# A change to a kernel

A Trainium2 kernel in raw Bass. Each change is traced through the code before it is run; then its result is given, and at the end why.

## The inputs

The reference program's inputs, by name, type and shape:

~~~text
x: float32 [8, 128, 256]
ctx_2048: float32 [8, 128, 256]
L0_attn_W_in: float32 [768, 256]
L0_attn_b_in: float32 [768]
L0_attn_W_out: float32 [256, 256]
L0_attn_b_out: float32 [256]
L0_xattn_W_fc: float32 [256, 256]
L0_xattn_b_fc: float32 [256]
L0_xattn_W_q: float32 [256, 256]
L0_xattn_b_q: float32 [256]
L0_xattn_W_k: float32 [256, 256]
L0_xattn_b_k: float32 [256]
L0_xattn_W_v: float32 [256, 256, 1, 1]
L0_xattn_b_v: float32 [256]
L0_ffn_gate_weight: float32 [64, 256]
L0_ffn_gate_up_weights: float32 [64, 256, 192]
L0_ffn_down_weights: float32 [64, 96, 256]
L1_attn_Wq: float32 [256, 256]
L1_attn_bq: float32 [256]
L1_attn_Wk: float32 [256, 256]
L1_attn_bk: float32 [256]
L1_attn_Wv: float32 [256, 256]
L1_attn_bv: float32 [256]
L1_attn_Wg: float32 [256, 256]
L1_attn_bg: float32 [256]
L1_attn_Wo: float32 [256, 256]
L1_attn_bo: float32 [256]
L1_xattn_Wq: float32 [512, 256]
L1_xattn_Wk: float32 [256, 64]
L1_xattn_Wv: float32 [256, 64]
L1_xattn_Wsk: float32 [256, 64]
L1_xattn_Wsv: float32 [256, 64]
L1_xattn_Wo: float32 [256, 256]
L1_ffn_router_weight: float32 [8, 256]
L1_ffn_gate_up_proj: float32 [8, 352, 256]
L1_ffn_down_proj: float32 [8, 256, 176]
L1_ffn_sh_gate_w: float32 [704, 256]
L1_ffn_sh_up_w: float32 [704, 256]
L1_ffn_sh_down_w: float32 [256, 704]
L1_ffn_shared_gate_w: float32 [1, 256]
~~~

## The kernel

This version passes the check below. Parts that the changes do not touch are left out, as marked.

~~~python
from contextlib import ExitStack
import numpy as np
import concourse.bass as bass
from concourse import mybir
F32 = mybir.dt.float32
F32R = mybir.dt.float32r
BF16 = mybir.dt.bfloat16
ALU = mybir.AluOpType
ACT = mybir.ActivationFunctionType
AX = mybir.AxisListType
P = 128
B = 8
T = B * P
D = 256
C = D // P
VW = 32
DH0, H0 = 16, 16
DH1, KV1, G1 = 8, 8, 4
HALF = 512
# ... lines 20 to 30 left out
def build(nc, a, out):
    ctx = ExitStack()
    with ctx:
        def sb(name, shape, dt=F32):
            return ctx.enter_context(nc.sbuf_tensor(name, shape, dt))
        sems = {}
        def S(name):
            if name not in sems:
                sems[name] = ctx.enter_context(nc.semaphore(name))
            return sems[name]
        loads = {}
        def const(layer, name, dt=F32):
            src = a[name]
# ... lines 44 to 48 left out
        def weight(layer, name):
            src = a[f"{layer}_{name}"]
# ... lines 51 to 59 left out
        W = {}
        XT = const("A", "x_t")
        hmask = const("A", "head_mask")
        causal = const("A2", "causal_bf16", BF16)
        ident16 = const("A2", "ident_bf16", BF16)
        ident = const("A2", "ident")
        X = const("A2", "x_rows")
        CTXT = const("B", "ctx_t")
# ... lines 68 to 75 left out
        assert filled["DE"] <= arena.shape[1]
        loads["D"].append((braw, a["D_brow"]))
# ... lines 78 to 89 stand in the diff
        vE = [sb(f"vE{u}", [P, 3 * KV1 * VW]) for u in range(3)]
        mcol = [sb(f"mcol{u}", [P, 32]) for u in range(2)]
# ... lines 92 to 95 left out
        pT = [sb(f"pT{u}", [P, 1024]) for u in range(2)]
        mx = [sb(f"mx{u}", [P, 8]) for u in range(2)]
        for u in range(2):
            loads["A"].append((v[u], a["A_ones_v"]))
        v3 = [x[:, :].rearrange("p (h w) -> p h w", w=VW)[:, :, 0:DH0] for x in v]
        oT = sb("oT", [P, 2, HALF])
# ... lines 102 to 108 stand in the diff
        agg = [sb(f"agg{u}", [P, 2]) for u in range(2)]
        newton8 = sb("newton8", [P, 5, 8])
        stats8 = sb("stats8", [P, B, 6])
        agg8 = sb("agg8", [P, B, 2])
# ... lines 113 to 119 stand in the diff
        rn = pT[0][:, 0:512]
        re = pT[0][:, 512:1024]
        f = [sb(f"f{u}", [P, 2 * D]) for u in range(2)]
        eg = [supT[u][:, :, :].rearrange("p c q -> p (c q)") for u in range(2)]
# ... lines 124 to 150 left out
        NW = 4
# ... lines 152 to 159 left out
        zero16 = sb("zero16", [P, HALF], BF16)
        ysb = e
        zsb = pT
# ... lines 163 to 169 stand in the diff
        Y = ps[:, 0:4, :]
        GU = [[ps[:, 4 + 2 * t + s, :] for s in range(2)] for t in range(2)]
        def tok(b):
            return bass.ds(b * P, P)
        def bc(ap, axis, n):
            x = ap.unsqueeze(axis)
# ... lines 176 to 188 stand in the diff
            return (L == "F") * per_block * BLOCKS["C"] + n
        EARLY = 5
        BEFORE = {"B": "A", "C": "B", "D": "C", "E": "D", "F": "E"}
        NEXT_IS_MOE = ("B", "E")
        def loaded(eng, layer):
            eng.wait_ge(S(f"{layer}_loaded"), 16 * len(loads[layer]))
        def settle(eng):
            eng.sem_inc(S("settled"), 1)
        def before_done(eng, L):
# ... lines 198 to 226 stand in the diff
            return n if 0 <= n < B else None
# ... lines 228 to 234 left out
        def moe_loads(sp, L):
# ... lines 236 to 238 left out
            def token_weights(x, k):
                runs = P // RUN[L]
                src = combine[L][bass.ds(x * runs, runs)]
                sp.dma_start(wbc[k][:, :], bc(src, 1, RUN[L])).then_inc(S(f"m_t{k}"), 16)
# ... lines 243 to 264 left out
            if L == "C":
                for M in ("D", "E"):
                    for t, src in loads[M]:
                        sp.dma_start(t[tuple(slice(None) for _ in t.shape)], src).then_inc(S(f"{M}_loaded"), 16)
            def refill(j, k):
                done = (j - 1) * (2 * NW) + 2 * k + 2
                sp.wait_ge(S("m_wl"), nm(L, 2, done))
                settle(sp)
                weights(j * NW + k, k)
                sp.wait_ge(S("m_a2"), nm(L, 2, done))
# ... lines 275 to 279 left out
            for k in range(BLOCKS[L] % NW):
# ... lines 281 to 296 stand in the diff
            load_weights("A")
            load_weights("A2")
            load_weights("B")
            moe_loads(sp, "C")
            def spread_queries(b):
                for t in range(2):
                    if b > 0:
                        sp.wait_ge(S("E_qma") if t else S("E_qm"), 4 * b if t else 2 * b)
                    for n, part, have in ((0, qh, "E_qh"), (2, qh, "E_qh"), (1, ql, "E_ql")):
                        sp.wait_ge(S(have), b + 1)
# ... lines 307 to 340 left out
            for h in range(2):
                sp.wait_ge(S("xn"), nb("F", 4 * h + 4))
# ... lines 343 to 345 left out
        def pe_T(pe, dst, w, src):
            for c in range(C):
                for k in range(C):
                    mm = pe.matmul(dst[:, c * P:(c + 1) * P], w[:, k, c * P:(c + 1) * P], src[:, k, :],
                                   start=(k == 0), stop=(k == C - 1))
            return mm
        def pe_rows(pe, dst, w, src):
# ... lines 353 to 482 stand in the diff
                if b > 0:
                    pe.wait_ge(S("D_rb"), 2 * b)
                    pe.wait_ge(S("D_ra"), b)
                    pe.wait_ge(S("D_v"), b)
                for n, w in enumerate(("wqk", "wgv")):
                    pe.matmul(ps[:, n, :], ones33[:, :], brow[:, n * HALF:(n + 1) * HALF], start=True, stop=False)
                    for k in range(C):
                        mm = pe.matmul(ps[:, n, :], XT[:, k, tok(b)], W["D", w][:, k, :], start=False, stop=(k == C - 1))
                    mm.then_inc(S("D_qkps" if n == 0 else "D_gvps"), 1)
            def sums(b):
# ... lines 493 to 502 left out
                for n, rows in enumerate((P // 2, P)):
                    for c in range(C):
                        for r in range(2):
                            k0, v0 = D + c * P + r * 64, c * D + r * P
                            mm = pe.matmul(ps[64 * r:64 * r + 64, 3, (n * C + c) * P:(n * C + c + 1) * P],
                                           f[u][0:rows, k0:k0 + 64], v[u][0:rows, v0:v0 + P], start=True, stop=True,
                                           tile_position=(0, 64 * r), skip_group_check=True)
# ... lines 510 to 543 left out
            def out_T(b):
                pe.wait_ge(S("E_an"), 2 * b + 2)
                for k in range(C):
                    mm = pe.transpose(MB[:, k * P:(k + 1) * P], an[:, k * P:(k + 1) * P], ident[:, :])
                mm.then_inc(S("E_atr"), 1)
            def out_project(b):
                pe.wait_ge(S("E_at"), b + 1)
                pe_rows(pe, MB[:, D:2 * D], W["E", "wo"], aT).then_inc(S("y"), 1)
            def x_T(b):
                pe.wait_ge(S("xn"), nb("E", b + 1))
                for k in range(C):
                    mm = pe.transpose(MB[:, k * P:(k + 1) * P], X[:, b, k * P:(k + 1) * P], ident[:, :])
                mm.then_inc(S("xtr"), 1)
# ... lines 557 to 677 left out
            def out_rows(b, r):
                pe.wait_ge(S("E_ot"), 2 * b + r + 1)
                if r == 0:
                    pe.wait_ge(S("xt"), nb("E", b + 1))
                else:
                    pe.wait_ge(S("E_an"), 2 * b + 1)
                for j in range(G1):
                    mm = pe.transpose(MB[:, j * P:(j + 1) * P], oT[:, r, (j % 2 * 2 + j // 2) * P:(j % 2 * 2 + j // 2 + 1) * P], ident[:, :])
                mm.then_inc(S("E_otr"), 1)
# ... lines 687 to 747 left out
        def pe_logits(pe, L, batches):
            w = 16 if L == "E" else E0
            for b in batches:
                pe.wait_ge(S("xt"), nb(L, b + 2))
                for c in range(C):
                    mm = pe.matmul(ps[:, 0, b * w:(b + 1) * w], XT[:, c, b * P:(b + 1) * P], W[L, "wr"][:, c, :],
                                   start=(c == 0), stop=(c == C - 1))
                mm.then_inc(S(f"{L}_lgps"), 1)
# ... lines 756 to 763 left out
        def pe_moe(pe, L):
# ... lines 765 to 806 left out
            for b in range(B):
                if b % 4 == 0:
                    pe.wait_ge(S("m_yt"), (L == "F") * 2 * C + b // 2 + 2)
# ... lines 810 to 813 left out
            if L == "C":
                for b in range(B):
                    pe.wait_ge(S("xn"), nb(L, b + 1))
                    for c in range(C):
                        mm = pe.transpose(ps[:, 2 * c + b // 4, (b % 4) * P:(b % 4 + 1) * P],
                                          X[:, b, c * P:(c + 1) * P], ident[:, :])
# ... lines 820 to 827 stand in the diff
            pe_moe(pe, "F")
        def act_x(act, L, b, bank):
# ... lines 830 to 889 stand in the diff
                act.wait_ge(S("D_gvps"), b + 1)
# ... lines 891 to 893 left out
                act.activation(eg[b % 2][:, :], ps[:, 1, 0:D], ACT.Exp, scale=-1.0).then_inc(S("D_eg"), 1)
                act.activation(v3[b % 2], ps[:, 1, D:2 * D].rearrange("p (h w) -> p h w", w=DH0), ACT.Copy)\
                   .then_inc(S("D_v"), 1)
            def exponentials(b):
# ... lines 898 to 900 left out
                act.activation(rn[:, :], rr[:, :], ACT.Relu, scale=-1.0).then_inc(S("D_rn"), 1)
                act.wait_ge(S("D_rn"), b + 1)
                act.activation(re[:, :], rn[:, :], ACT.Exp, scale=-1.0).then_inc(S("D_re"), 1)
# ... lines 904 to 924 left out
            def out_T(b):
                act.wait_ge(S("E_atr"), b + 1)
                act.activation(aT[:, :, :].rearrange("p c q -> p (c q)"), MB[:, 0:D], ACT.Copy)\
                   .then_inc(S("E_at"), 1)
# ... lines 929 to 959 left out
            def exps(b, k):
                n = b * STEPS + k
                act.wait_ge(S("E_sts"), n + 1)
                if n >= 8:
                    act.wait_ge(S("E_pv"), (n - 8) // 6 + 1)
                act.activation(PRING[n % 8], TRING[n % 3], ACT.Exp, scale=scale).then_inc(S("E_exp"), 1)
            def outputs(b, r):
                act.wait_ge(S("E_pv"), 2 * b + r + 1)
                if b > 0:
                    act.wait_ge(S("E_otr"), 2 * b - 1 + r)
                act.activation(oT[:, r, :].rearrange("p (x h q) -> p h x q", x=4, h=2),
                               OBK.rearrange("p (h x q) -> p h x q", x=4, h=2), ACT.Copy).then_inc(S("E_ot"), 1)
# ... lines 972 to 1043 left out
        def act_moe(act, L):
# ... lines 1045 to 1065 left out
            if L == "C":
                for h in range(2):
                    act.wait_ge(S("xtr"), nb(L, 4 * h + 4))
                    for c in range(C):
                        act.activation(XT[:, c, h * HALF:(h + 1) * HALF], ps[:, 2 * c + h, :], ACT.Copy)\
# ... lines 1071 to 1077 stand in the diff
            act_router(act, "E")
            act_moe(act, "F")
        def dve_stats(dve, L, b, u):
            dve.wait_ge(S("z"), nb(L, b + 2))
            dve.bn_stats(stats[:, :], z[u][:, :]).then_inc(S("stats"), 1)
# ... lines 1083 to 1157 stand in the diff
                rb3 = rb[:, :].rearrange("p (n two) -> p n two", two=2)
                dve.wait_ge(S("D_qkps"), b + 1)
                dve.tensor_tensor(ra[:, :], ps[:, 0, :], W["D", "cos"][:, :], ALU.mult).then_inc(S("D_ra"), 1)
                dve.tensor_tensor(rb3[:, :, 0], qk3[:, :, 1], W["D", "sin_lo"][:, :], ALU.mult).then_inc(S("D_rb"), 1)
                dve.tensor_tensor(rb3[:, :, 1], qk3[:, :, 0], W["D", "sin_hi"][:, :], ALU.mult).then_inc(S("D_rb"), 1)
# ... lines 1163 to 1166 left out
                dve.tensor_tensor(rr[:, :], ra[:, :], rb[:, :], ALU.add).then_inc(S("D_rr"), 1)
# ... lines 1168 to 1195 left out
            def residual(b):
                dve.wait_ge(S("y"), nb("E", b + 1))
                dve.tensor_tensor(z[b % 2][:, :], MB[:, D:2 * D], X[:, b, :], ALU.add).then_inc(S("z"), 1)
                dve_stats(dve, "E", b, b % 2)
            def normalized(L, b):
                u = b % 2
                dve.wait_ge(S("rstd"), nb(L, b + 1))
                dve.tensor_scalar(X[:, b, :], z[u][:, :], agg[u][:, 0:1], rstd[u][:, :], ALU.subtract, ALU.mult)\
                    .then_inc(S("xn"), 1)
# ... lines 1205 to 1359 left out
        def dve_moe(dve, L):
# ... lines 1361 to 1382 left out
            for h in range(2):
# ... lines 1384 to 1391 left out
                for b in range(4 * h, 4 * h + 4):
                    dve.wait_ge(S("stats"), nb(L, b + 1))
                    dve.bn_aggr(agg8[:, b, :], stats8[:, b, :]).then_inc(S("agg"), 1)
            for b in range(B):
                dve.wait_ge(S("agg"), nb(L, b + 1))
                dve.wait_ge(S("rstd"), nb(L, b // 4 * 4 + 4))
                dve.tensor_scalar(X[:, b, :], zsb[b // 4][:, (b % 4) * D:(b % 4 + 1) * D], agg8[:, b, 0:1],
                                  rstd8[:, b:b + 1], ALU.subtract, ALU.mult).then_inc(S("xn"), 1)
# ... lines 1400 to 1406 stand in the diff
            dve_router(dve, "E")
            dve_moe(dve, "F")
        def newton(pool, L, b, n, var, tmp, y):
            st = S("newton")
            v_, p_, t0, t1, t2 = (tmp[:, k] for k in range(5))
# ... lines 1412 to 1420 left out
            then(pool.tensor_scalar(t2, t1, -0.5, 1.5, ALU.mult, ALU.add), 5)
            pool.tensor_tensor(y, t2, p_, ALU.mult).then_inc(S("rstd"), n)
        def pool_rstd(pool, L, b, u):
# ... lines 1424 to 1468 stand in the diff
                    pool.dma_start(shared[u][96:KR, :], a["E_qrow"].bitcast(F32R)).then_inc(S("alibi_rows"), 16)
                    for t in range(2):
# ... lines 1471 to 1493 left out
        def pool_moe(pool, L):
# ... lines 1495 to 1524 left out
            for h in range(2):
# ... lines 1526 to 1539 stand in the diff
def constants():
    def bf16(x):
        return (np.ascontiguousarray(x, np.float32).view(np.uint32) >> 16).astype(np.uint16)
# ... lines 1543 to 1549 stand in the diff
        return np.where((delta >= 0) & (delta < width), np.float32(0), big)
    early, late, every = np.arange(64), 64 + np.arange(64), np.arange(P)
# ... lines 1552 to 1560 left out
    def ones_col(heads, at):
        row = np.zeros((heads, VW), np.float32)
# ... lines 1563 to 1577 left out
    for row in (-slope[:, None] * pos, slope[:, None] + 0 * pos):
        row = row.astype(np.float32).reshape(KV1, 2, 2, 2, 64).transpose(0, 3, 2, 1, 4).reshape(-1)
# ... lines 1580 to 1600 left out
        head, (e, u), tail = w.shape[:at], w.shape[at:at + 2], w.shape[at + 2:]
# ... lines 1602 to 1604 left out
        nb = BLOCKS[layer]
# ... lines 1606 to 1628 left out
    turn = np.arange(D).reshape(2, 2, 64).transpose(1, 0, 2).reshape(-1)
# ... lines 1630 to 1656 left out
~~~

## The check

Each version is built for the chip and then run in the instruction-level simulator with its race detector on. The run must end, and the outputs must be finite and agree with the reference within bounds. A version can fail by a data race, a semaphore race, a deadlock, NaN or inf, wrong values, a read of memory that it has not written, or a refusal by the build. The simulator fills memory that was never written with NaN and refuses most reads of bytes that still belong to an earlier tile. The race detector takes semaphore waits and drains, with what follows from them, as order. Queue order serves between TensorE's matmuls and transposes, except in the row-tile case below; on another engine it does not order a compute instruction's write after an earlier compute instruction's read, whatever the distance. It also counts as data races, when nothing orders them, two engines on one PSUM bank and 32-partition quadrant, reads included; two matmuls from different row tiles of one tiling mode into one bank and quadrant; and two Pool instructions in which different Q7 cores both read or both write the same 16 partitions, the cores being counted from each operand's start partition. A wait on an engine's compute instruction covers its earlier compute instructions. Most reads of SBUF or PSUM bytes last written under another tensor's name are refused, padding included.

## Change 1, to the kernel above

~~~diff
--- before.py
+++ after.py
@@ -78,12 +78,12 @@
         gmask = const("E", "group_mask")
         smask = [const("E", f"smask{h}_bf16", BF16) for h in range(2)]
         tmask = [const("E", f"tmask{h}_bf16", BF16) for h in range(2)]
-        xs = [sb(f"xs{u}", [P, C, P]) for u in range(2)]
-        cs = [sb(f"cs{u}", [P, C, P]) for u in range(2)]
-        refT = [sb(f"refT{u}", [P, C, P]) for u in range(2)]
+        refT = [sb(f"refT{u}", [P, C, P]) for u in range(3)]
         supT = [sb(f"supT{u}", [P, C, P]) for u in range(2)]
         qT = [sb(f"qT{u}", [P, C, P]) for u in range(2)]
         kbd = [sb(f"kbd{u}", [P, C, 8, P]) for u in range(2)]
+        k2 = [m[:, 0, 0:2 * C, :].rearrange("p (c s) k -> p c s k", c=C) for m in kbd]
+        bk2 = [sb(f"bk2{L}", [P, C, 2]) for L in "AB"]
         shared = [sb(f"shared{u}", [P, KV1 * G1 * P], F32R) for u in range(3)]
         qm = [m[:, :].rearrange("p (g h q) -> p g h q", g=KV1, h=2) for m in shared]
         kT = [[sb(f"kT{u}{t}", [P, 2 * P], F32R) for t in range(2)] for u in range(3)]
@@ -102,7 +102,7 @@
         rden = sb("rden", [P, 2, 16])
         an = sb("an", [P, D])
         aT = sb("aT", [P, C, P])
-        xb = sb("xb", [P, D])
+        xb = [sb(f"xb{u}", [P, D]) for u in range(2)]
         z1 = sb("zsum", [P, D])
         z = [sb(f"z{u}", [P, D]) for u in range(2)]
         stats = sb("stats", [P, 6])
@@ -113,7 +113,6 @@
         rstd8 = sb("rstd8", [P, B])
         rstd = [sb(f"rstd{u}", [P, 1]) for u in range(2)]
         minus_half = sb("minus_half", [P, 4])
-        xn = [sb(f"xn{u}", [P, D]) for u in range(2)]
         ra = e[0][:, 512:1024]
         rb = e[1][:, 0:512]
         rr = e[1][:, 512:1024]
@@ -163,7 +162,7 @@
         combine = {L: nc.dram_tensor(f"combine_{L}", [BLOCKS[L] * P // RUN[L], T], F32).ap() for L in "CF"}
         shared_row = nc.dram_tensor("shared_row", [1, T], F32).ap()
         ps = ctx.enter_context(nc.psum_tensor("ps", [P, 8, HALF], F32))
-        SLOT = [ps[:, 2 * s:2 * s + 2, :] for s in range(2)]
+        SC = ps[:, 0:4, :].rearrange("p r (c s k) -> p r c s k", c=C, s=2)
         PT = [ps[:, 4 + s, :] for s in range(2)]
         OB = ps[:, 6, :]
         MB = ps[:, 7, :]
@@ -176,13 +175,9 @@
             shape = list(x.shape)
             shape[axis] = n
             return x.to_broadcast(shape)
-        ATTN = ("A", "B", "D", "E")
-        UNITS = {"A": 2, "B": 2}
         ORDER = "ABCDEF"
         def nb(L, n):
             return ORDER.index(L) * B + n
-        def nu(L, n):
-            return sum(UNITS[M] * B for M in ORDER[:ORDER.index(L)] if M in UNITS) + n
         def nh(L, n):
             return (L == "F") * 2 * BLOCKS["C"] + n
         def nm(L, per_block, n):
@@ -198,29 +193,11 @@
             if L in BEFORE:
                 p = BEFORE[L]
                 eng.wait_ge(S("xt"), nb(L, 1))
-                if L == "F":
-                    eng.wait_ge(S("xn"), nb("F", 0))
-                else:
-                    eng.wait_ge(S("xrow"), nb(L, 2))
+                eng.wait_ge(S("xn"), nb(L, 0))
                 if p in NEXT_IS_MOE:
                     eng.wait_ge(S(f"{p}_cT"), 2 if p == "B" else 1)
-        def two_layers(eng, part, turn_L, turn_M, L, M):
-            def turn(fn, x, i, s, *have):
-                fn(s, *((x, i - k) if h else None for k, h in enumerate(have)))
-            def loop(fn, x):
-                with eng.Fori(0, B // 2 - 1) as j:
-                    turn(fn, x, j * 2 + 2, 0, True, True, True)
-                    turn(fn, x, j * 2 + 3, 1, True, True, True)
-            x = part(eng, L)
-            turn(turn_L, x, 0, 0, True, False, False)
-            turn(turn_L, x, 1, 1, True, True, False)
-            loop(turn_L, x)
-            y = part(eng, M)
-            turn_L(0, (y, 0), (x, B - 1), (x, B - 2))
-            turn_M(1, (y, 1), (y, 0), (x, B - 1))
-            loop(turn_M, y)
-            turn(turn_M, y, B, 0, False, True, True)
-            turn(turn_M, y, B + 1, 1, False, False, True)
+        def item(t):
+            return ("A", t) if 0 <= t < B else ("B", t - B) if B <= t < 2 * B else (None, None)
         def first(i):
             return isinstance(i, int) and i == 0
         def at(n):
@@ -281,16 +258,8 @@
                 refill(BLOCKS[L] // NW, k)
         @block.sync
         def _(sp):
-            sp.sem_inc(S("sub"), 2)
             sp.sem_inc(S("z"), 1)
-            sp.sem_inc(S("trb"), 2)
-            sp.sem_inc(S("pca"), 1)
-            sp.sem_inc(S("pcb"), 1)
-            sp.sem_inc(S("pv"), 2)
             sp.sem_inc(S("xt"), 1)
-            sp.sem_inc(S("xrow"), 2)
-            for L in "AB":
-                sp.sem_inc(S(f"{L}_vps"), 2)
             def load_weights(L):
                 for t, src in loads[L]:
                     sp.dma_start(t[tuple(slice(None) for _ in t.shape)], src).then_inc(S(f"{L}_loaded"), 16)
@@ -353,130 +322,126 @@
             for k in range(C):
                 mm = pe.matmul(dst, src[:, k, :], w[:, k, :], start=(k == 0), stop=(k == C - 1))
             return mm
-        def pe_attention(pe, L):
-            U = UNITS[L]
-            loaded(pe, L)
-            def slot(s, n):
-                return SLOT[(1 - s + n) % 2]
-            def project(i, s):
-                pe.wait_ge(S(f"{L}_xs"), i + 1)
-                if L == "B" or not first(i):
-                    pe.wait_ge(S("sub"), nu(L, i * 2 + 1))
-                sl = SLOT[(s + 1) % 2]
+        def pe_self_cross(pe):
+            def context(i):
+                L, b = item(i)
+                if i == B:
+                    loaded(pe, "B")
+                pe.wait_ge(S("xt"), nb("A", b + 2))
+                pe.wait_ge(S("pc"), 4 * i - 4)
+                pe_T(pe, PT[1][:, 0:D], W["B", "wfc"], XT[:, :, tok(b)])
+                pe_T(pe, PT[1][:, D:2 * D], W["B", "wfc"], CTXT[:, :, tok(b)]).then_inc(S("fcps"), 1)
+            def project(i):
+                L, b = item(i)
                 if L == "A":
-                    pe_T(pe, sl[:, 0, 0:D], W[L, "wq"], xs[s])
-                    pe_T(pe, sl[:, 0, D:2 * D], W[L, "wk"], xs[s]).then_inc(S("A_qkps"), 1)
-                if L == "B":
-                    pe_T(pe, sl[:, 0, 0:D], W[L, "wfc"], xs[s])
-                    pe_T(pe, sl[:, 0, D:2 * D], W[L, "wfc"], cs[s]).then_inc(S("B_fcps"), 1)
-            def project2(i, s):
+                    if i > 1:
+                        pe.wait_ge(S("pc"), 4 * i - 4)
+                    if i == 1:
+                        pe.wait_ge(S("v"), 1)
+                    q_, k_, v_ = XT[:, :, tok(b)], XT[:, :, tok(b)], XT[:, :, tok(b)]
+                else:
+                    pe.wait_ge(S("fc"), 4 * b + 4)
+                    q_, k_, v_ = refT[i % 3], supT[i % 2], supT[i % 2]
+                pe_T(pe, PT[0][:, 0:D], W[L, "wq"], q_)
+                pe_T(pe, PT[0][:, D:2 * D], W[L, "wk"], k_).then_inc(S("qkps"), 1)
+                pe_rows(pe, PT[1][:, 0:D], W[L, "wv"], v_).then_inc(S("vps"), 1)
+            def scores(i):
+                L, b = item(i)
+                if i == 0:
+                    loaded(pe, "A2")
+                pe.wait_ge(S("q"), 2 * i + 2)
+                pe.wait_ge(S("kb"), 4 * i + 4)
+                if i > 0:
+                    pe.wait_ge(S("sub"), 2 * i)
                 if L == "A":
-                    pe_rows(pe, SLOT[(s + 1) % 2][:, 1, 0:D], W[L, "wv"], xs[s]).then_inc(S("A_vps"), 1)
-                if L == "B":
-                    sl = SLOT[(s + 1) % 2]
-                    pe.wait_ge(S("B_fc"), i * 4 + 4)
-                    pe_T(pe, sl[:, 1, 0:D], W[L, "wq"], refT[s])
-                    pe_T(pe, sl[:, 1, D:2 * D], W[L, "wk"], supT[s]).then_inc(S("B_qkps"), 1)
-                    pe_rows(pe, sl[:, 0, 0:D], W[L, "wv"], supT[s]).then_inc(S("B_vps"), 1)
-            def scores(b, s, n):
-                g = b * U + n
-                u = 1 - s
-                sl = slot(s, n)
-                if n == 0 and L == "A" and first(b):
-                    loaded(pe, "A2")
-                pe.wait_ge(S(f"{L}_q"), b * 2 + n + 1)
-                pe.wait_ge(S(f"{L}_kbd"), b * 2 + n + 1)
-                if n == 0:
-                    pe.wait_ge(S("sub"), nu(L, g + 2))
+                    for r in range(4):
+                        pe.matmul(ps[:, r, :], ident16[:, :], causal[:, :], start=True, stop=False, skip_group_check=True)
+                for c in range(C):
+                    for r in range(4):
+                        lo = slice(32 * r, 32 * r + 32)
+                        mm = pe.matmul(ps[:, r, c * D:(c + 1) * D], qT[i % 2][lo, c, :], k2[i % 2][lo, c],
+                                       start=(L == "B"), stop=True, tile_position=(32 * r, 0), skip_group_check=True)
+                mm.then_inc(S("sps"), 1)
+            def transposes(i, u):
+                pe.wait_ge(S("exp"), 2 * i + u + 1)
+                if u == 0:
+                    pe.wait_ge(S("q"), 2 * min(i + 2, 2 * B))
+                    pe.wait_ge(S("kb"), 4 * min(i + 2, 2 * B))
+                    pe.wait_ge(S("v"), min(i + 2, 2 * B))
                 else:
-                    pe.wait_ge(S(f"{L}_v"), b + 1)
+                    pe.wait_ge(S("pc"), 4 * i + 2)
                 for h in range(2):
-                    if L == "A":
-                        pe.matmul(sl[:, h, :], ident16[:, :], causal[:, :], start=True, stop=False)
-                    mm = pe.matmul(sl[:, h, :], qT[u][:, n, :], kbd[u][:, n, 4 * h:4 * h + 4, :],
-                                   start=(L == "B"), stop=True)
-                mm.then_inc(S("sps"), 1)
-            def transposes(b, n):
-                g = b * U + n
-                pe.wait_ge(S("exp"), nu(L, g + 1))
-                for h, (free, done) in enumerate((("pca", "tra"), ("pcb", "trb"))):
-                    pe.wait_ge(S(free), nu(L, g + 1))
                     for q in range(4):
-                        at = (h * 4 + q) * P
-                        mm = pe.transpose(PT[h][:, q * P:(q + 1) * P], e[n % 2][:, at:at + P], ident[:, :])
-                    mm.then_inc(S(done), 1)
-            def values(b, s, n):
-                g = b * U + n
-                u = 1 - s
-                pe.wait_ge(S("pca"), nu(L, g + 2))
-                pe.wait_ge(S("pcb"), nu(L, g + 2))
-                if n == 0:
-                    if not (L == "A" and isinstance(b, int) and b == 0):
-                        pe.wait_ge(S("ot"), {"A": 0, "B": B}[L] + b)
-                for h in range(8):
-                    r, blk, head = 32 * (h % 4), 2 * n + h // 4, 8 * n + h
-                    mm = pe.matmul(OB[r:r + VW, blk * P:(blk + 1) * P], v[u][:, head * VW:(head + 1) * VW],
-                                   pT[n % 2][:, h * P:(h + 1) * P], start=True, stop=True,
-                                   tile_position=(0, r))
+                        at_ = (h * 4 + q) * P
+                        mm = pe.transpose(PT[h][:, q * P:(q + 1) * P], e[u][:, at_:at_ + P], ident[:, :])
+                    mm.then_inc(S("tr"), 1)
+            def values(i, u):
+                pe.wait_ge(S("pc"), 4 * i + 2 * u + 2)
+                if u == 0:
+                    pe.wait_ge(S("v"), i + 1)
+                    if i > 0:
+                        pe.wait_ge(S("ot"), i)
+                for c in range(C):
+                    for m in range(4):
+                        head, j = 8 * c + 4 * u + m, (m // 2) * 4 + 2 * c + m % 2
+                        mm = pe.matmul(OB[32 * m:32 * m + 32, (2 * c + u) * P:(2 * c + u + 1) * P],
+                                       v[i % 2][:, head * VW:(head + 1) * VW], pT[u][:, j * P:(j + 1) * P],
+                                       start=True, stop=True, tile_position=(0, 32 * m))
                 mm.then_inc(S("pv"), 1)
-            def out_rows(c, r):
-                pe.wait_ge(S("ot"), {"A": 0, "B": B}[L] + c + r + 1)
-                pe.wait_ge(S("xt"), nb(L, c + 1))
+            def out_rows(i):
+                pe.wait_ge(S("ot"), i + 1)
+                pe.wait_ge(S("z"), i + 1)
+                if i >= 2:
+                    pe.wait_ge(S("xt"), i)
                 for k in range(4):
-                    mm = pe.transpose(MB[:, k * P:(k + 1) * P], oT[:, r, k * P:(k + 1) * P], ident[:, :])
-                mm.then_inc(S(f"{L}_otr"), 1)
-            def out_T(c):
-                pe.wait_ge(S(f"{L}_an"), c + 1)
+                    mm = pe.transpose(MB[:, k * P:(k + 1) * P], oT[:, 0, k * P:(k + 1) * P], ident[:, :])
+                mm.then_inc(S("otr"), 1)
+            def out_T(i):
+                pe.wait_ge(S("an"), i + 1)
                 for k in range(C):
                     mm = pe.transpose(MB[:, k * P:(k + 1) * P], an[:, k * P:(k + 1) * P], ident[:, :])
-                mm.then_inc(S(f"{L}_atr"), 1)
-            def out_project(c):
-                pe.wait_ge(S(f"{L}_at"), c + 1)
-                pe_rows(pe, MB[:, D:2 * D], W[L, "wo"], aT).then_inc(S("y"), 1)
-            def ref_rows(c, s):
-                pe.wait_ge(S("B_an"), c + 1)
+                mm.then_inc(S("A_atr"), 1)
+            def out_project(i):
+                pe.wait_ge(S("A_at"), i + 1)
+                pe_rows(pe, MB[:, D:2 * D], W["A", "wo"], aT).then_inc(S("y"), 1)
+            def ref_rows(i):
+                pe.wait_ge(S("an"), i + 1)
                 for k in range(C):
-                    mm = pe.transpose(MB[:, D + k * P:D + (k + 1) * P], refT[s][:, k, :], ident[:, :])
+                    mm = pe.transpose(MB[:, D + k * P:D + (k + 1) * P], refT[i % 3][:, k, :], ident[:, :])
                 mm.then_inc(S("y"), 1)
-            def x_T(c, s):
-                pe.wait_ge(S("xn"), nb(L, c + 1))
+            def x_T(i):
+                L, b = item(i)
+                pe.wait_ge(S("xn"), i + 1)
+                pe.wait_ge(S("z"), min(i + 3, 2 * B + 1))
                 for k in range(C):
-                    mm = pe.transpose(MB[:, k * P:(k + 1) * P], xn[s][:, k * P:(k + 1) * P], ident[:, :])
+                    mm = pe.transpose(MB[:, k * P:(k + 1) * P], X[:, b, k * P:(k + 1) * P], ident[:, :])
                 mm.then_inc(S("xtr"), 1)
-            return dict(L=L, project=project, project2=project2, scores=scores, transposes=transposes,
-                        values=values, out_rows=out_rows, out_T=out_T, out_project=out_project,
-                        ref_rows=ref_rows, x_T=x_T)
-        def pe_two(s, p, c, f):
-            (P_, pb), (C_, cb), (F_, fb) = (x or (None, None) for x in (p, c, f))
-            if f:
-                F_["out_rows"](fb, 0)
-            if c:
-                C_["scores"](cb, s, 1)
-            if f and F_["L"] == "B":
-                F_["ref_rows"](fb, s)
-            if f and F_["L"] == "A":
-                F_["out_T"](fb)
-            if p:
-                P_["project"](pb, s)
-            if f and F_["L"] == "A":
-                F_["out_project"](fb)
-            if p and P_["L"] == "A":
-                P_["project2"](pb, s)
-            if c:
-                C_["transposes"](cb, 0)
-            if p and P_["L"] == "B":
-                P_["project2"](pb, s)
-            if c:
-                C_["transposes"](cb, 1)
-                C_["values"](cb, s, 0)
-            if p:
-                P_["scores"](pb, 1 - s, 0)
-            if c:
-                C_["values"](cb, s, 1)
-            if f:
-                if not c:
-                    pe_logits(nc.tensor, F_["L"], range(EARLY))
-                F_["x_T"](fb, s)
+            loaded(pe, "A")
+            for t in range(2 * B + 4):
+                (lp, _), (ls, _), (lo, _), (lx, _) = item(t), item(t - 1), item(t - 2), item(t - 4)
+                if lx:
+                    x_T(t - 4)
+                if lp == "B":
+                    context(t)
+                if ls:
+                    scores(t - 1)
+                if lo:
+                    out_rows(t - 2)
+                if lp:
+                    project(t)
+                if lo == "A":
+                    out_T(t - 2)
+                if lo == "B":
+                    ref_rows(t - 2)
+                if ls:
+                    transposes(t - 1, 0)
+                if lo == "A":
+                    out_project(t - 2)
+                if ls:
+                    transposes(t - 1, 1)
+                    values(t - 1, 0)
+                    values(t - 1, 1)
+            pe_logits(pe, "B", range(B))
         LATE = {B + 1: (B - 4,), B + 2: (B - 3, B - 2), B + 3: (B - 1,)}
         def pe_linear_cross(pe):
             def project(b):
@@ -820,8 +785,7 @@
                     mm.then_inc(S("xtr"), 1)
         @block.tensor
         def _(pe):
-            two_layers(pe, pe_attention, pe_two, pe_two, "A", "B")
-            pe_logits(pe, "B", range(EARLY, B))
+            pe_self_cross(pe)
             pe_moe(pe, "C")
             pe_linear_cross(pe)
             pe_logits(pe, "E", range(EARLY, B))
@@ -830,60 +794,70 @@
             act.wait_ge(S("xtr"), nb(L, b + 1))
             act.activation(XT[:, :, tok(b)], bank[:, 0:D].rearrange("p (c q) -> p c q", c=C), ACT.Copy)\
                .then_inc(S("xt"), 1)
-        def act_attention(act, L):
-            U = UNITS[L]
-            scale = 0.25
-            loaded(act, L)
-            def relu(i, s):
-                act.wait_ge(S("B_fcps"), i + 1)
-                for n, dst in enumerate((refT, supT)):
+        def act_self_cross(act):
+            def context(i):
+                L, b = item(i)
+                act.wait_ge(S("fcps"), b + 1)
+                if b >= 3:
+                    act.wait_ge(S("y"), i - 2)
+                if b >= 2:
+                    act.wait_ge(S("vps"), i - 1)
+                for n, dst in enumerate((refT[i % 3], supT[i % 2])):
                     for c in range(C):
-                        at = n * D + c * P
-                        act.activation(dst[s][:, c, :], SLOT[(s + 1) % 2][:, 0, at:at + P], ACT.Relu,
-                                       bias=W[L, "bfc"][:, c:c + 1]).then_inc(S("B_fc"), 1)
-            def queries(i, s):
-                act.wait_ge(S(f"{L}_qkps"), i + 1)
+                        act.activation(dst[:, c, :], PT[1][:, n * D + c * P:n * D + (c + 1) * P], ACT.Relu,
+                                       bias=W["B", "bfc"][:, c:c + 1]).then_inc(S("fc"), 1)
+            def queries_keys(i):
+                L, b = item(i)
+                act.wait_ge(S("qkps"), i + 1)
+                if i >= 2:
+                    act.wait_ge(S("sps"), i - 1)
                 for c in range(C):
-                    act.activation(qT[s][:, c, :], SLOT[(s + 1) % 2][:, 0 if L == "A" else 1, c * P:(c + 1) * P],
-                                   ACT.Identity, bias=W[L, "bq"][:, c:c + 1]).then_inc(S(f"{L}_q"), 1)
-            def exps(b, n):
-                act.wait_ge(S("sub"), nu(L, b * U + n + 3))
-                act.activation(e[n % 2][:, :], e[n % 2][:, :], ACT.Exp, scale=scale).then_inc(S("exp"), 1)
-            def copies(b, n):
-                g = b * U + n
-                act.wait_ge(S("pv"), nu(L, g + 1))
-                for h, (ready, done) in enumerate((("tra", "pca"), ("trb", "pcb"))):
-                    act.wait_ge(S(ready), nu(L, g + 1 + 2 * h))
-                    act.activation(pT[n % 2][:, h * HALF:(h + 1) * HALF], PT[h], ACT.Copy).then_inc(S(done), 1)
-            def outputs(b, r):
-                act.wait_ge(S("pv"), nu(L, b * U + (r + 1) * U + 2))
-                act.activation(oT[:, r, :], OB, ACT.Copy).then_inc(S("ot"), 1)
-            def out_T(c):
-                act.wait_ge(S(f"{L}_atr"), c + 1)
-                act.activation(aT[:, :, :].rearrange("p c q -> p (c q)"), MB[:, 0:D], ACT.Copy)\
-                   .then_inc(S(f"{L}_at"), 1)
-            return dict(L=L, relu=relu, queries=queries, exps=exps, copies=copies, outputs=outputs, out_T=out_T)
-        def act_two(s, p, c, f):
-            (P_, pb), (C_, cb), (F_, fb) = (x or (None, None) for x in (p, c, f))
-            if c:
-                C_["exps"](cb, 0)
-            if f and F_["L"] == "A":
-                F_["out_T"](fb)
-            if p and P_["L"] == "B":
-                P_["relu"](pb, s)
-            if c:
-                C_["exps"](cb, 1)
-            if p and P_["L"] == "A":
-                P_["queries"](pb, s)
-            if c:
-                C_["copies"](cb, 0)
-            if p and P_["L"] == "B":
-                P_["queries"](pb, s)
-            if c:
-                C_["copies"](cb, 1)
-                C_["outputs"](cb, 0)
-            if f:
-                act_x(nc.scalar, F_["L"], fb, MB)
+                    act.activation(qT[i % 2][:, c, :], PT[0][:, c * P:(c + 1) * P], ACT.Identity,
+                                   bias=W[L, "bq"][:, c:c + 1]).then_inc(S("q"), 1)
+                if i % B == 0:
+                    act.wait_ge(S("bk2"), 2 * (i // B) + 2)
+                for c in range(C):
+                    for n in range(2):
+                        act.activation(k2[i % 2][:, c, n, :], PT[0][:, D + c * P:D + (c + 1) * P], ACT.Identity,
+                                       bias=bk2[i // B][:, c, n:n + 1], scale=hmask[:, n:n + 1]).then_inc(S("kb"), 1)
+            def exps(i, u):
+                act.wait_ge(S("sub"), 2 * i + u + 1)
+                act.activation(e[u][:, :], e[u][:, :], ACT.Exp, scale=0.25).then_inc(S("exp"), 1)
+            def copies(i, u):
+                if i > 0:
+                    act.wait_ge(S("pv"), 2 * i - 1 + u)
+                for h in range(2):
+                    act.wait_ge(S("tr"), 4 * i + 2 * u + h + 1)
+                    act.activation(pT[u][:, h * HALF:(h + 1) * HALF], PT[h], ACT.Copy).then_inc(S("pc"), 1)
+            def outputs(i):
+                act.wait_ge(S("pv"), 2 * i + 2)
+                if i > 0:
+                    act.wait_ge(S("otr"), i)
+                act.activation(oT[:, 0, :], OB, ACT.Copy).then_inc(S("ot"), 1)
+            def out_T(i):
+                act.wait_ge(S("A_atr"), i + 1)
+                act.activation(aT[:, :, :].rearrange("p c q -> p (c q)"), MB[:, 0:D], ACT.Copy).then_inc(S("A_at"), 1)
+            loaded(act, "A")
+            for t in range(2 * B + 4):
+                (lp, _), (ls, _), (lo, _), (lx, bx) = item(t), item(t - 1), item(t - 2), item(t - 4)
+                if lo:
+                    outputs(t - 2)
+                if lx:
+                    act_x(act, lx, bx, MB)
+                if lp == "B":
+                    if t == B:
+                        loaded(act, "B")
+                    context(t)
+                if ls:
+                    exps(t - 1, 0)
+                if lp:
+                    queries_keys(t)
+                if lo == "A":
+                    out_T(t - 2)
+                if ls:
+                    exps(t - 1, 1)
+                    copies(t - 1, 0)
+                    copies(t - 1, 1)
         def act_linear_cross(act):
             scale = float(1.0 / np.sqrt(np.float32(DH1)))
             def gates(b):
@@ -1071,7 +1045,7 @@
                            .then_inc(S("xt"), 2)
         @block.scalar
         def _(act):
-            two_layers(act, act_attention, act_two, act_two, "A", "B")
+            act_self_cross(act)
             act_router(act, "B")
             act_moe(act, "C")
             act_linear_cross(act)
@@ -1083,75 +1057,80 @@
             dve.wait_ge(S("stats"), nb(L, b + 1))
             settle(dve)
             dve.bn_aggr(agg[u][:, :], stats[:, :]).then_inc(S("agg"), 1)
-        def dve_x(dve, L, b, u):
-            dve.wait_ge(S("rstd"), nb(L, b + 1))
-            dve.wait_ge(S("xrow"), nb(L, b + 1))
-            dve.tensor_scalar(xn[u][:, :], z[u][:, :], agg[u][:, 0:1], rstd[u][:, :], ALU.subtract, ALU.mult)\
-               .then_inc(S("xn"), 1)
-        def dve_attention(dve, L):
-            U = UNITS[L]
-            loaded(dve, L)
-            def keys(i, s):
-                dve.wait_ge(S(f"{L}_q"), i * 2 + 2)
+        def dve_self_cross(dve):
+            def masked_biases(n):
+                L = "AB"[n]
+                loaded(dve, L)
                 for c in range(C):
-                    at = D + c * P
-                    dve.scalar_tensor_tensor(kbd[s][:, c], bc(SLOT[(s + 1) % 2][:, 0 if L == "A" else 1, at:at + P], 1, 8),
-                                             W[L, "bk"][:, c:c + 1], bc(hmask[:, :], 2, P), ALU.add, ALU.mult)\
-                       .then_inc(S(f"{L}_kbd"), 1)
-            def values(i, s):
-                src = SLOT[(s + 1) % 2][:, 1 if L == "A" else 0, 0:D].rearrange("p (h w) -> p h w", w=DH0)
-                dve.wait_ge(S(f"{L}_vps"), i + 3)
+                    dve.tensor_scalar(bk2[n][:, c, :], hmask[:, 0:2], W[L, "bk"][:, c:c + 1], None, ALU.mult)\
+                       .then_inc(S("bk2"), 1)
+            def unit(i, u):
+                if u == 0:
+                    dve.wait_ge(S("sps"), i + 1)
+                s3 = SC[:, 2 * u:2 * u + 2].rearrange("p r c s k -> p (r c s) k")
+                dve.reduce_max(mx[u][:, :], s3, AX.X).then_inc(S("mx"), 1)
+                dve.wait_ge(S("mx"), 2 * i + u + 1)
+                if i > 0:
+                    dve.wait_ge(S("tr"), 4 * i - 2 + 2 * u)
+                dve.tensor_tensor(e[u][:, :].rearrange("p (h k) -> p h k", h=8), s3, bc(mx[u][:, :], 2, P),
+                                  ALU.subtract).then_inc(S("sub"), 1)
+            def values(i):
+                L, b = item(i)
+                src = PT[1][:, 0:D].rearrange("p (h w) -> p h w", w=DH0)
+                dve.wait_ge(S("vps"), i + 1)
+                if i >= 2:
+                    dve.wait_ge(S("pv"), 2 * i - 2)
                 if L == "A":
-                    dve.tensor_tensor(v3[s], src, W[L, "bv"].rearrange("p (h w) -> p h w", w=DH0), ALU.add)\
-                       .then_inc(S("A_v"), 1)
+                    dve.tensor_tensor(v3[i % 2], src, W[L, "bv"].rearrange("p (h w) -> p h w", w=DH0), ALU.add)\
+                       .then_inc(S("v"), 1)
                 else:
-                    dve.tensor_copy(v3[s], src).then_inc(S("B_v"), 1)
-            def unit(b, s, n):
-                g = b * U + n
-                hn = 8
-                sl = SLOT[(1 - s + n) % 2]
-                s3 = sl.rearrange("p a (h k) -> p (a h) k", k=1024 // hn)
-                dve.wait_ge(S("sps"), nu(L, g + 1))
-                dve.reduce_max(mx[n % 2][:, 0:hn], s3, AX.X).then_inc(S("mx"), 1)
-                dve.wait_ge(S("mx"), nu(L, g + 1))
-                dve.wait_ge(S("trb"), nu(L, g + 1))
-                dve.tensor_tensor(e[n % 2][:, :].rearrange("p (h k) -> p h k", h=hn), s3,
-                                  bc(mx[n % 2][:, 0:hn], 2, 1024 // hn), ALU.subtract).then_inc(S("sub"), 1)
-            def normalize(c, r):
-                dve.wait_ge(S(f"{L}_otr"), c + 1)
+                    dve.tensor_copy(v3[i % 2], src).then_inc(S("v"), 1)
+            def normalize(i):
+                dve.wait_ge(S("otr"), i + 1)
                 o = MB.rearrange("p (h w) -> p h w", w=VW)
                 dve.reciprocal(rden[:, 0, :], o[:, :, DH0]).then_inc(S("rden"), 1)
-                dve.wait_ge(S("rden"), {"A": 0, "B": B}[L] + c + 1)
+                dve.wait_ge(S("rden"), i + 1)
+                if 0 < i < B:
+                    dve.wait_ge(S("A_atr"), i)
+                if i == B:
+                    dve.wait_ge(S("A_atr"), B)
                 dve.tensor_tensor(an[:, :].rearrange("p (h w) -> p h w", w=DH0), o[:, :, 0:DH0],
-                                  bc(rden[:, 0, :], 2, DH0), ALU.mult).then_inc(S(f"{L}_an"), 1)
-            def residual(c, s):
-                dve.wait_ge(S("y"), nb(L, c + 1))
-                dve.wait_ge(S("xb"), c + 1 + B * ATTN.index(L))
+                                  bc(rden[:, 0, :], 2, DH0), ALU.mult).then_inc(S("an"), 1)
+            def residual(i):
+                L, b = item(i)
+                dve.wait_ge(S("y"), i + 1)
+                dve.wait_ge(S("xb"), i + 1)
                 if L == "B":
-                    dve.wait_ge(S("B_an"), c + 1)
+                    dve.wait_ge(S("an"), i + 1)
                     dve.tensor_tensor(z1[:, :], MB[:, D:2 * D], an[:, :], ALU.add).then_inc(S("B_z1"), 1)
-                    dve.wait_ge(S("B_z1"), c + 1)
-                    dve.tensor_tensor(z[s][:, :], z1[:, :], xb[:, :], ALU.add).then_inc(S("z"), 1)
+                    dve.wait_ge(S("B_z1"), b + 1)
+                    dve.tensor_tensor(z[i % 2][:, :], z1[:, :], xb[i % 2][:, :], ALU.add).then_inc(S("z"), 1)
                 else:
-                    dve.tensor_tensor(z[s][:, :], MB[:, D:2 * D], xb[:, :], ALU.add).then_inc(S("z"), 1)
-                dve_stats(dve, L, c, s)
-            return dict(L=L, keys=keys, values=values, unit=unit, normalize=normalize, residual=residual)
-        def dve_two(s, p, c, f):
-            (P_, pb), (C_, cb), (F_, fb) = (x or (None, None) for x in (p, c, f))
-            if c:
-                C_["unit"](cb, s, 0)
-            if f:
-                F_["normalize"](fb, 0)
-            if c:
-                C_["unit"](cb, s, 1)
-            if f:
-                F_["residual"](fb, s)
-            if p:
-                P_["keys"](pb, s)
-            if f:
-                dve_x(nc.vector, F_["L"], fb, s)
-            if p:
-                P_["values"](pb, s)
+                    dve.tensor_tensor(z[i % 2][:, :], MB[:, D:2 * D], xb[i % 2][:, :], ALU.add).then_inc(S("z"), 1)
+                dve_stats(dve, L, b, i % 2)
+            def normalized(i):
+                L, b = item(i)
+                dve.wait_ge(S("rstd"), i + 1)
+                dve.wait_ge(S("xb"), i + 1)
+                dve.tensor_scalar(X[:, b, :], z[i % 2][:, :], agg[i % 2][:, 0:1], rstd[i % 2][:, :],
+                                  ALU.subtract, ALU.mult).then_inc(S("xn"), 1)
+            masked_biases(0)
+            for t in range(2 * B + 3):
+                (lp, _), (ls, _), (lo, _), (lx, _) = item(t), item(t - 1), item(t - 2), item(t - 3)
+                if t == 2:
+                    masked_biases(1)
+                if ls:
+                    unit(t - 1, 0)
+                if lo:
+                    normalize(t - 2)
+                if ls:
+                    unit(t - 1, 1)
+                if lp:
+                    values(t)
+                if lx:
+                    normalized(t - 3)
+                if lo:
+                    residual(t - 2)
         def dve_linear_cross(dve):
             def rotary(b):
                 qk3 = ps[:, 0, :].rearrange("p (n two) -> p n two", two=2)
@@ -1400,7 +1379,7 @@
         @block.vector
         def _(dve):
             dve.memset(zero16[:, :], 0.0).then_inc(S("zero16"), 1)
-            two_layers(dve, dve_attention, dve_two, dve_two, "A", "B")
+            dve_self_cross(dve)
             dve_router(dve, "B")
             dve_moe(dve, "C")
             dve_linear_cross(dve)
@@ -1424,45 +1403,27 @@
             pool.wait_ge(S("agg"), nb(L, b + 1))
             settle(pool)
             newton(pool, L, b, 1, agg[u][:, 1:2], newton8[:, :, 0:1], rstd[u][:, :])
-        def pool_keep(pool, L, b, u):
-            pool.wait_ge(S("xn"), nb(L, b + 1))
-            settle(pool)
-            pool.tensor_copy(X[:, bass.ds(b, 1), :].rearrange("p b d -> p (b d)"), xn[u][:, :])\
-                .then_inc(S("xrow"), 1)
-        def pool_attention(pool, L):
-            loaded(pool, L)
-            if L == "B":
-                pool.wait_ge(S(f"{BEFORE[L]}_vps"), B + 2)
-            def stage(i, s):
-                pool.wait_ge(S(f"{L}_vps"), i + 1)
+        def pool_self_cross(pool):
+            def residual(i):
+                L, b = item(i)
+                if L == "A" and b == 0:
+                    loaded(pool, "A2")
+                if L == "B" and b == 0:
+                    loaded(pool, "B")
+                if i >= 2:
+                    pool.wait_ge(S("z"), i)
+                if L == "B":
+                    pool.wait_ge(S("xn"), b + 1)
                 settle(pool)
-                if L == "A" and isinstance(i, int) and i == 1:
-                    loaded(pool, "A2")
-                if L == "B":
-                    pool.wait_ge(S("xt"), nb(BEFORE[L], i + 2))
-                    settle(pool)
-                if L == "B":
-                    pool.tensor_copy(cs[s][:, :, :], CTXT[:, :, tok(i)])
-                pool.tensor_copy(xs[s][:, :, :], XT[:, :, tok(i)]).then_inc(S(f"{L}_xs"), 1)
-            def residual(c):
-                pool.wait_ge(S("z"), nb(L, c + 1))
-                settle(pool)
-                if L == "B":
-                    pool.wait_ge(S("xrow"), nb(BEFORE[L], c + 3))
-                    settle(pool)
-                row = X[:, bass.ds(c, 1), :].rearrange("p b d -> p (b d)")
-                bias = {"A": "bo", "B": "bv"}[L]
-                pool.tensor_tensor(xb[:, :], row, W[L, bias][:, :], ALU.add).then_inc(S("xb"), 1)
-            return dict(L=L, stage=stage, residual=residual)
-        def pool_turn(s, p, c, f):
-            (P_, pb), (F_, fb) = (x or (None, None) for x in (p, f))
-            if p:
-                P_["stage"](pb, s)
-            if f:
-                F_["residual"](fb)
-            if f:
-                pool_rstd(nc.gpsimd, F_["L"], fb, s)
-                pool_keep(nc.gpsimd, F_["L"], fb, s)
+                pool.tensor_tensor(xb[i % 2][:, :], X[:, b, :], W[L, "bo" if L == "A" else "bv"][:, :], ALU.add)\
+                    .then_inc(S("xb"), 1)
+            loaded(pool, "A")
+            residual(0)
+            for t in range(2, 2 * B + 2):
+                if t - 1 < 2 * B:
+                    residual(t - 1)
+                L, b = item(t - 2)
+                pool_rstd(pool, L, b, t % 2)
         def pool_linear_cross(pool):
             def alibi_rows():
                 for u in range(3):
@@ -1526,14 +1487,11 @@
                 four = slice(4 * h, 4 * h + 4)
                 pool.wait_ge(S("agg"), nb(L, 4 * h + 4))
                 newton(pool, L, 4 * h, 4, agg8[:, four, 1], newton8[:, :, four], rstd8[:, four])
-            if L == "C":
-                pool.wait_ge(S("xn"), nb(L, B))
-                pool.sem_inc(S("xrow"), B)
         @block.gpsimd
         def _(pool):
             pool.memset(minus_half[:, :], -0.5).then_inc(S("half"), 1)
             pool.wait_ge(S("half"), 1)
-            two_layers(pool, pool_attention, pool_turn, pool_turn, "A", "B")
+            pool_self_cross(pool)
             pool_moe(pool, "C")
             pool_linear_cross(pool)
             pool_moe(pool, "F")
@@ -1543,7 +1501,7 @@
     big = np.float32(-1e30)
     q, k = np.arange(P)[:, None], np.arange(P)[None, :]
     c = {}
-    c["head_mask"] = (np.arange(P)[:, None] // DH0 == np.arange(8)[None, :]).astype(np.float32)
+    c["head_mask"] = (np.arange(P)[:, None] % 32 // DH0 == np.arange(2)[None, :]).astype(np.float32)
     c["causal_bf16"] = bf16(np.tile(np.where(k > q, big, np.float32(0)), (1, 4)))
     def window(q, tokens, width):
         delta = q[:, None] - tokens[None, :]
~~~

### Trace

1. Hunks in order.
- Buffers: `xs`, `cs`, `xn` go; `refT` gets three slots, `xb` two; `k2` is a view of `kbd`, `bk2` is new.
- PSUM: `SLOT` becomes `SC` over banks 0-3. `PT` stays banks 4-5, `OB` 6, `MB` 7.
- Helpers: `ATTN`, `UNITS`, `nu`, `two_layers` go; `item(t)` maps 0-7 to A and 8-15 to B. `before_done` now waits on `xn`.
- Sync: presets of `sub`, `trb`, `pca`, `pcb`, `pv`, `xrow`, `A_vps` and `B_vps` go; `z` and `xt` keep 1.
- PE, ACT, DVE and Pool each get one unrolled `*_self_cross`; Pool's `xrow` increment after the MoE goes.
- `head_mask` becomes [128, 2].

2. Is the head mapping right? `scores` puts head 8c+2r+s in bank r, column c·256+s·128. `unit(i,u)` flattens banks 2u and 2u+1 to j=(r-2u)·4+2c+s. `values` takes head 8c+4u+m at `(m // 2) * 4 + 2 * c + m % 2`, which matches with m=2(r-2u)+s. Its output is block 2c+u, partitions 32m, so block k holds heads 4k..4k+3 and `out_rows` restores order. The mask `% 32 // DH0` selects s inside each 32 partitions. Values agree.

3. Row tiles: row tile r writes only bank r, and both c of one r share that row tile. For A the full-height causal matmul starts all columns and the tiles add; it spans all row groups, so it is not another row tile of the same mode. For B each `start=True` clears bits, while the finished columns keep their data. Operands start at partition 32r, as `tile_position` says. Legal.

4. `k2`: ACT computes hmask·k + hmask·bk. `bk2` is written by `masked_biases(0)` before the loop and `masked_biases(1)` at t=2; ACT waits `bk2` 2 at i=0 and 4 at i=8. Both are written before being read.

5. Banks 4-5. At t=1, `scores(0)` waits q 2 and kb 4, and `project(1)` adds v 1, so PT[0] and PT[1] of item 0 have been read. For t=5, `project(5)` waits pc 16, the copies through item 3; `transposes(3,0)` at t=4 waited q 10, kb 20, v 5, the reads of item 4. At t=8, `context(8)` waits pc 28 and `project(8)` waits fc 4. In `transposes(i,1)`, pc 4i+2 covers the two copies of unit 0. No overlap.

6. Does the pipeline block? In trip t=5 ACT runs outputs(3), act_x(1), exps(4,0), queries_keys(5), out_T(3), exps(4,1), copies(4). PE runs x_T(1), scores(4), out_rows(3), project(5), out_T(3), transposes(4,0), out_project(3), then transposes(4,1) and values. out_rows(3) needs outputs(3), which leads ACT's trip; act_x(1) needs only x_T(1), which leads PE's. transposes(4,0) needs v 6 from DVE values(5), after unit(4,1), which needs sps 5 and tr 16 from trip 4. Pool residual(4) needs z 4, from DVE residual(2) at t=4. No cycle.

7. DVE reuse. `mx[u]` is overwritten after sps i+1, whose scores waited sub 2i, so the previous read is finished. `z[i%2]` in residual(i) waits y i+1; PE passed x_T(i-2), with xn i-1, before that y, so normalized(i-2) is finished. `stats` is protected because normalized(i-1) waits rstd i, which follows agg i. `an` is covered by A_atr for A and by the B_z1 wait for B. `xb[i%2]` waits z ≥ i, residual(i-2). `X[:, b]` is overwritten only after xb i+1. All are ordered.

8. Bank 7 (`MB`). In a middle trip t=10: x_T(6) waits z 9, so residual(7) has read MB. out_rows(8) waits z 9 and `xt` 8, and act_x(6) makes xt 8, so the ACT copy of x_T(6) is finished. ref_rows(8) waits an 9. At t=11, x_T(7) waits z 10, residual(8). Thus the protection of act_x's read of MB against the next PE write is only the line `pe.wait_ge(S("xt"), i)` in `out_rows`; `x_T` itself has no `xt` wait.

9. Does that protection last through the drain trips?
- t=17: x_T(13), then out_rows(15) waits xt 15, which is act_x(13). ref_rows(15) follows.
- t=18: item(16) is (None, None), so no out_rows runs. x_T(14) waits xn 15 and z min(17,17)=17, then writes `MB[:, 0:256]` and increments xtr to 15.
- t=19: x_T(15) waits xn 16 and z min(18,17)=17, then writes the same `MB[:, 0:256]`.
Between them ACT runs act_x(14): it waits xtr 15, reads `bank[:, 0:D]` of MB and raises xt to 16. Nothing on PE waits for xt 16 before x_T(15).

10. Could xn 16 imply that read by another route? normalized(15) waits rstd 16 and xb 16. rstd 16 follows agg 16, then z 17, then y 16 from ref_rows(15) at PE trip 17. That PE instruction precedes x_T(14), so it cannot follow act_x(14). Pool's xb 16 waits z 15 and xn 8. None passes through xt 16. The z wait is already met at t=18. The first xt wait after it is in `pe_logits`, too late. The order between act_x(14)'s read and x_T(15)'s write is therefore absent. They touch the same bytes of bank 7 on two engines, also the collision the Trainium skill's PSUM page warns of. In time, stats and Newton steps probably let the copy finish first, so the values could well be right, but for these two instructions the detector counts only waits and drains, with what follows from them.

11. Remaining places. `pe_logits("B")` reuses bank 0 after PE passed exp 32, which follows DVE's last sub. XT of B is overwritten only after xtr, later than context. The `refT` slot of i-3 is freed by y i-2, the `supT` slot by vps i-1. Weights are waited for with `loaded` on PE, ACT, DVE and Pool. Whether left-out lines still name `nu`, `SLOT` or `xrow` cannot be seen, so no finding rests on it.

12. Forecast: the head mapping, bank sharing in the steady state and progress hold. The fault is in the last two trips: x_T(15) may overwrite MB while act_x(14) reads it, with no wait ordering them. It is met on every schedule by an order-based detector, so a data race on PSUM bank 7 is expected.

Verdict before the run: it fails with a data race (chance of passing: 7 in 100).

### Result

The version failed with a data race.

~~~text
PsumBankConflict: PSUM bank conflict (core 0): PE WRITE(ps) and the earlier Activation READ(ps) both use PSUM bank 7, partitions 0-31, and nothing orders them: the earlier instruction is Activation instruction #263 and engine PE is only synchronized with Activation instructions through #262.
Prior Instruction I-5102 : ACT Activation wait:S[xtr]>=15 out=[dt.float32@c_x_t_set+768:[[2048, 128], [1024, 2], [1, 128]]] in=[dt.float32@ps_set+3584:[[4096, 128], [1, 256]], 0, 1, 0] func=ActivationFunctionType.Copy  update:S[xt]++1
Current Instruction I-2141 :  PE Matmult wait:S[z]>=17 out=[dt.float32@ps_set+3584:[[4096, 128], [1, 128]]] in=[dt.float32@c_ident_set:[[128, 128], [1, 128]], dt.float32@c_x_rows_set+1792:[[2048, 128], [1, 128]]] start_tensor_calc=True stop_tensor_calc=True is_transpose=True tile_size=(128, 128) tile_position=(0, 0) 
~~~

## Trying a fix

Steps 9 and 10 of the trace found this. I-5102, waiting `xtr` 15, is `act_x` of item 14. I-2141, waiting `z` 17, is the first transpose of `x_T(15)`: `c_x_rows_set+1792` is 7·256, row block 7. A repair can order the two through `xt` 16.

~~~diff
--- before.py
+++ after.py
@@ -414,4 +414,5 @@
                 pe.wait_ge(S("xn"), i + 1)
                 pe.wait_ge(S("z"), min(i + 3, 2 * B + 1))
+                pe.wait_ge(S("xt"), i + 1)
                 for k in range(C):
                     mm = pe.transpose(MB[:, k * P:(k + 1) * P], X[:, b, k * P:(k + 1) * P], ident[:, :])
~~~

With the preset of 1, `act_x(i-1)` raises `xt` to i+1, so `x_T(15)` now waits for 16. Earlier items gain nothing new, because `out_rows` of the trip before already waited for that count, and item 0 meets the preset. ACT reaches `act_x(14)` after `xtr` 15 from the preceding PE trip, so no cycle appears. The remaining risk is a fault this stop hid, in the hand-over to MoE layer C or in left-out lines. Chance of passing: 84 in 100.

The patched version passed the check.

The pass confirms that the wait for `xt` 16 before `x_T(15)` was what the check lacked, and that the check finds no second fault behind it; it says nothing of values or timing on a chip, where it was not run. The patch cures the fault. It gives up only the freedom of that transpose to start before `act_x(14)` ends. The same wait in `normalized`, ahead of `xn`, would also order the two, through `xn` 16; that version was not run.

## Why change 1 failed

The deciding rule stands in the check and in the Trainium skill's PSUM page: two engines on one bank and quadrant need an order, reads included. Before the change, each turn that ran `x_T` first ran `out_rows` for the same block, with `pe.wait_ge(S("xt"), nb(L, c + 1))`. On a chip an overlap would raise `PSUM_COLLISION` and spoil data; the statistics and Newton chain likely outlasts the copy, but nothing guarantees it.

The trace in hindsight. Step 9 decided it, by running the drain trips past the last `out_rows`; step 10 closed the other routes, through rstd, y and xb. Both hold.

Recounted: with the preset of 1, xt 15 is `act_x(13)` and xt 16 is `act_x(14)`. z 17 is `residual(15)`, and pc 28, tr 16 and q 10 agree with the code.

The pass of the patched version settles step 11's doubt about left-out lines still naming `nu`, `SLOT` or `xrow`. For the simulator it also bears out the row-tile sharing of step 3 and the progress of step 6. Step 10's guess that the copy would finish first in time was not tested.

To carry over. When a pipeline is restaged so that a buffer's release wait sits in another stage's function, run the drain trips where that stage no longer issues, and check that each remaining write of the buffer is still ordered after the reads before it, by its own wait or through another.
